# A change to a kernel

A Trainium2 kernel in raw Bass. Each change is traced through the code before it is run; then its result is given, and at the end why.

## The inputs

From the reference program:

~~~python
kernel_name = 'mk_decoder_preln_d2_seqx_r8_962f89'
~~~

The reference program's inputs, by name, type and shape:

~~~text
x: float32 [16, 64, 128]
ctx_1024: float32 [16, 64, 128]
mask_Bx1x1xS2_fk0: float32 [16, 1, 1, 64]
L0_attn_Wq: float32 [128, 128]
L0_attn_Wk: float32 [32, 128]
L0_attn_Wv: float32 [32, 128]
L0_attn_Wp: float32 [128, 128]
L0_attn_q_gain: float32 [16]
L0_xattn_Wq: float32 [128, 128]
L0_xattn_bq: float32 [128]
L0_xattn_Wk: float32 [128, 128]
L0_xattn_bk: float32 [128]
L0_xattn_Wv: float32 [128, 128]
L0_xattn_bv: float32 [128]
L0_xattn_Wo: float32 [128, 128]
L0_xattn_bo: float32 [128]
L0_ffn_gate_w: float32 [128, 8]
L0_ffn_w1: float32 [8, 128, 512]
L0_ffn_w2: float32 [8, 512, 128]
L0_ffn_w3: float32 [8, 128, 512]
L1_attn_Wqk_w: float32 [256, 128]
L1_attn_Wqk_b: float32 [256]
L1_attn_Wv_w: float32 [128, 128]
L1_attn_Wv_b: float32 [128]
L1_attn_Wn_w: float32 [16, 128]
L1_attn_Wn_b: float32 [16]
L1_attn_Wo_w: float32 [128, 128]
L1_attn_Wo_b: float32 [128]
L1_ffn_w1: float32 [128, 512]
L1_ffn_b1: float32 [512]
L1_ffn_w2: float32 [512, 128]
L1_ffn_b2: float32 [128]
~~~

## The kernel

This version passes the check below. Parts that the changes do not touch are left out, as marked.

~~~python
from contextlib import ExitStack
import numpy as np
import concourse.bass as bass
from concourse import mybir
F32 = mybir.dt.float32
BF16 = mybir.dt.bfloat16
I32 = mybir.dt.int32
ALU = mybir.AluOpType
ACT = mybir.ActivationFunctionType
X = mybir.AxisListType.X
P = 128
D = 128
BATCH, SEQ = 16, 64
NT = BATCH * SEQ // P
NQ = NT // 2
H, HD, NG, NR = 16, 8, 4, 4
E, F, FC = 8, 512, 4
# ... lines 18 to 23 stand in the diff
OW = H * AUG
FIX = 256.0
# ... lines 26 to 28 left out
SIZE = (4, 4)
# ... lines 30 to 40 left out
JOBS = [(j[0], int(j[1])) for j in (
    "A0 A1 A3 A2 A4 B0 B1 B3 B2 A7 A6 A5 B4 B7 B5 B6 D0 D2 D1 D3 D4 D5 D7 D6").split()]
# ... lines 43 to 49 stand in the diff
    'rotB': -30, 'route': -300, 'rstd': -100, 'scat': -30, 'scores': 30, 'shift': -10, 'sim': 300, 'stats': -30,
    'take': -100, 'text': 30, 'textin': 30, 'tk': 30, 'tkin': -300, 'tn': -30, 'tnT': -300, 'tnin': -30,
# ... lines 52 to 62 stand in the diff
    def add(name, i, engine, cost, after, bank=None, emptied_by=()):
        st[name, i] = (engine, cost, [a for a in after if a and a[1] >= 0], bank, emptied_by)
    where = {j: n for n, j in enumerate(JOBS)}
    a_jobs, d_jobs = ([n for n, (L, _) in enumerate(JOBS) if L == k] for k in "AD")
    for n, (L, t) in enumerate(JOBS):
        def before(name, n=n):
            return name, n - DEEP
        A, masked = L == "A", L != "D"
# ... lines 71 to 75 left out
        add("front", n, "vector", 1.68 if A else 0.38, [("rstd", n), before("xT"), k >= 4 and ("rotB", a_jobs[k - 4])])
        add("xT", n, "tensor", 0.1, [("front", n), before("proj"), before("projv")], "Mp", [("xTin", n)])
# ... lines 78 to 88 stand in the diff
            add("proj", n, "tensor", 0.45 if L == "B" else 0.9, [("xTin", n), filled], "Qp", [("take", n)])
        if L == "D":
# ... lines 91 to 103 left out
        add("values", n, "tensor", 1.92, [("exps" if masked else "shift", n), L == "D" and ("add", n), A and ("qkvout", n),
                                          L == "B" and ("tvin", t // 2), before("yT")], "Op", [("norm", n)])
# ... lines 106 to 113 left out
    for i in range(4):
        add("tk", i, "tensor", 1.6, [("textin", i // 2 * 2), ("textin", i // 2 * 2 + 1), ("params", 0)], f"FU{i % 2}", [("tkin", i)])
# ... lines 116 to 122 stand in the diff
        add("text", i, "tensor", 0.25, [], "Mp", [("textin", i)])
        add("textin", i, "scalar", 0.42, [("text", i)])
# ... lines 125 to 127 left out
    for q in range(NQ):
# ... lines 129 to 133 left out
        add("logits", q, "tensor", 0.4, [("pTin", q)], "Mp", [("lgcopy", q)])
        add("lgcopy", q, "vector", 0.2, [("logits", q), ("mults", GROUP[2 * q] - 1)])
# ... lines 136 to 145 stand in the diff
        add("gath", i, "pool", 1.0, [("Y", u) for u in range(UNITS) if UNIT[u][0] == GROUP[i // 2]])
    for t in range(NT):
# ... lines 148 to 157 left out
        add("gu", u, "tensor", 0.88, [("xgTin", u // 2), ("W", u // 2)], f"FU{u % 2}", [("gate", u)])
# ... lines 159 to 163 left out
    for p in range(NQ):
# ... lines 165 to 173 left out
        add("got", p, "tensor", 0.45, [("pickin", p)], "Op", [("gadd", p)])
# ... lines 175 to 177 left out
        add("zT", p, "tensor", 0.22, [("znorm", p)], "Qp", [("zTin", p)])
        add("zTin", p, "scalar", 0.42, [("zT", p), ("sim", p)])
# ... lines 180 to 191 stand in the diff
            turn_of[name, i] = name, last[name]
        last[name] = i
# ... lines 194 to 196 left out
def plan():
    st, turn_of = stages()
    followers, path = {}, {}
    for s, (_, _, after, _, _) in st.items():
# ... lines 201 to 213 left out
    order = {e: [] for e in engines}
    ready = {e: [] for e in engines}
    missing = {s: len(st[s][2]) for s in st}
# ... lines 217 to 224 stand in the diff
            empties.setdefault(r, []).append(s)
    def banks(s):
        return ("FU0", "FU1") if st[s][3] == "FU" else (st[s][3],)
    events = [(t, 1, ()) for t in free_at.values()]
    while events:
        now = min(e[0] for e in events)
        for event in sorted(e for e in events if e[0] == now):
            events.remove(event)
            s = event[2]
            if not s:
                continue
            for filler in empties.get(s, ()):
                for bank in banks(filler):
                    full[bank] -= 1
            for f in followers.get(s, ()):
                missing[f] -= 1
                if not missing[f]:
                    ready[st[f][0]].append(f)
# ... lines 243 to 253 stand in the diff
                order[e].append(s)
                waiting.discard(s)
# ... lines 256 to 262 left out
def build(nc, d, out):
    ctx = ExitStack()
    with ctx:
        def sb(name, shape, dt=F32):
            return ctx.enter_context(nc.sbuf_tensor(name, shape, dt))
        def sem(name):
            return ctx.enter_context(nc.semaphore(name))
# ... lines 270 to 278 left out
        text = sb("text", [P, NT, D])
# ... lines 280 to 283 left out
        ident, emask = const(P), const(4)
        causalT, causal_add, causalT_add = const(64), const(64), const(64)
        rope_c, rope_s = const(20, HD), const(20, HD)
        iota8, iota64 = const(E), const(64)
        before_tok, ebase, ltri = const(P), const(E), const(E, E)
        params_a = sb("params_a", [P, d["params_a"].shape[1]])
        param = carve(params_a)
        w_qkv, w_p, gain = param(192), param(D), param(20)
        params = sb("params", [P, d["params"].shape[1]])
# ... lines 293 to 299 left out
        f_w1, f_b1, f_w2, f_b2 = param(F), param(FC), param(FC, D), param(D)
        wbuf = sb("wbuf", [P, WB, WROW])
        identb = sb("identb", [P, P], BF16)
        causal_b, causalT_b = sb("causal_b", [P, 64], BF16), sb("causalT_b", [P, 64], BF16)
# ... lines 304 to 306 left out
        before_b = sb("before_b", [P, P], BF16)
        tern = sb("tern", [P, 320], BF16)
        tq = sb("tq", [P, 320])
        wabs = sb("wabs", [P, 4])
        alphas = sb("alphas", [P, 4])
        inv_alphas = sb("inv_alphas", [P, 4])
        alpha20 = sb("alpha20", [P, 20])
        cgain, sgain = sb("cgain", [P, 20, HD]), sb("sgain", [P, 20, HD])
        e20, ginv = sb("e20", [P, 20]), sb("ginv", [P, 4, 1])
        mask_row = sb("mask_row", [1, NT * P + P])
        shared = sb("keyT", [P, 8 * NT * P])
# ... lines 318 to 322 left out
        rstd = sb("rstd", [P, NT])
        norms, xnorm = sb("norms", [P, NT]), sb("xnorm", [P, NT])
        text_sum = sb("text_sum", [P, NT])
# ... lines 326 to 336 left out
        rms = sb("rms", [P, 2, 2, 20])
# ... lines 338 to 377 left out
        base, hot, kept, zz, chosen = (by_group(n, lambda n, _: [P, 2, n, E]) for n in ("base", "hot", "kept", "zz", "chosen"))
        thr, zsum, slot_f = (by_group(n, lambda n, _: [P, 2, n]) for n in ("thr", "zsum", "slot_f"))
        mult = by_group("mult", lambda n, _: [P, 2, n], shared=False)
        slot, home = (by_group(n, lambda n, _: [P, 2, n], I32, shared=False) for n in ("slot", "home"))
        tied, absl, place = (by_group(n, lambda n, _: [P, n, E]) for n in ("tied", "absl", "place"))
# ... lines 383 to 390 left out
        xzT = sb("xzT", [P, 2, P])
        sim, sim2 = sb("sim", [P, 2, 64]), sb("sim2", [P, 2, 64])
# ... lines 393 to 399 stand in the diff
        quarter = sb("quarter", [P, 1])
        Sp = ctx.enter_context(nc.psum_tensor("Sp", [P, 1024], F32))
        FU = ctx.enter_context(nc.psum_tensor("FU", [P, 2, 512], F32))
        Qp = ctx.enter_context(nc.psum_tensor("Qp", [P, 512], F32))
        Op = ctx.enter_context(nc.psum_tensor("Op", [P, 512], F32))
        Mp = ctx.enter_context(nc.psum_tensor("Mp", [P, 512], F32))
        AC = ctx.enter_context(nc.psum_tensor("AC", [P, 512], F32))
        dma_x, dma_text, dma_const, dma_param_a, dma_param = (sem(n) for n in (
            "x_loaded", "text_loaded", "consts_loaded", "params_a_loaded", "params_loaded"))
        w_loaded, xg_loaded, y_stored = ([sem(f"{n}{i}") for i in range(WB)] for n in ("w_loaded", "xg_loaded", "y_stored"))
# ... lines 410 to 417 stand in the diff
        text_mm, text_in, tn_mm, tn_in = sem("text_mm"), sem("text_in"), sem("tn_mm"), sem("tn_in")
        S = {n: sem("S_" + n) for n in (
            "var_ready rstd_ready xn_ready xT_mm xT_in proj_mm projv_mm turn_mm took scores_mm shifted maxT_mm q_shifted again_mm "
            "exps_ready pv_mm normed quantised yT_mm yT_in out_mm x_updated biased qkv_in rms_ready rms_in rotated added n_in").split()}
# ... lines 422 to 428 stand in the diff
        def nth(n, kinds):
            return sum(k in kinds for k in kind[:n])
# ... lines 431 to 435 left out
        def _(sp):
            sp.dma_start(params_a[:, :], d["params_a"]).then_inc(dma_param_a, 16)
            sp.dma_start(text[:, :, :], d["ctx"].rearrange("(t p) n -> p t n", p=P)).then_inc(dma_text, 16)
# ... lines 439 to 444 stand in the diff
            def weights_in(u):
                g, j = UNIT[u]
                sp.wait_ge(C["tab_ready"], g + 1)
                if u >= WB:
                    sp.wait_ge(C["down_mm"], u - WB + 1)
                row = sp.value_load(tab[g][0:1, 0, j:j + 1], min_val=0, max_val=(E - 1) * P)
                sp.dma_start(wbuf[:, u % WB, :], d["w"][bass.ds(row, P), :]).then_inc(w_loaded[u % WB], 16)
            def rows_in(u):
                g, j = UNIT[u]
                sp.wait_ge(C["tab_ready"], g + 1)
                sp.wait_ge(scattered[g], 16 * 2 * SIZE[g])
                if u >= WB:
                    sp.wait_ge(C["xgT_mm"], u - WB + 1)
                row = sp.value_load(tab[g][0:1, 1, j:j + 1], min_val=0, max_val=E * REGION - P)
                sp.dma_start(xg[:, u % WB, :], d["xg"][g][bass.ds(row, P), :]).then_inc(xg_loaded[u % WB], 16)
# ... lines 460 to 463 left out
            pieces = dict(W=weights_in, X=rows_in, Y=rows_out)
# ... lines 465 to 472 left out
        def _(pool):
# ... lines 474 to 485 left out
            def unit_h(u):
# ... lines 487 to 490 left out
            def rstd_one(n):
# ... lines 492 to 494 left out
            def add_out_bias(n):
                t = tile[n]
                pool.wait_ge(dma_param, 16)
                pool.wait_ge(S["xn_ready"], n + 1)
                nc.gpsimd.tensor_tensor(x[:, t, :], x[:, t, :], b_out[kind[n]], ALU.add).then_inc(S["biased"], 1)
            def scatter(i):
# ... lines 501 to 503 left out
                pool.wait_ge(C["xn_ready"], t // 2 + 1)
                pool.wait_ge(cleared, 16 * NGRP)
                nc.gpsimd.indirect_dma_start(d["xg"][g], bass.IndirectOffsetOnAxis(slot[g][:, k, t - FIRST[g]:t - FIRST[g] + 1], 0),
                                             xall[:, t, :], None).then_inc(scattered[g], 16)
            def gather(i):
# ... lines 509 to 511 left out
                for b in range(WB):
                    pool.wait_ge(y_stored[b], 16 * len(range(b, UNITS_END[g], WB)))
# ... lines 514 to 528 stand in the diff
                power(rms[:, i % 2, 1, :], rms[:, i % 2, 0, :], minus_half).then_inc(S["rms_in"], 1)
            def text_norms(_):
                pool.wait_ge(tsum_ready, 1)
                power(norms[:, :], text_sum[:, :], half_).then_inc(tnorm_ready, 1)
            def rstd_experts(q):
                tt = slice(2 * q, 2 * q + 2)
                pool.wait_ge(C["var_ready"], q + 1)
                power(rstd[:, tt], powed[:, 0, tt], minus_half).then_inc(C["rstd_ready"], 1)
            def powers_match(p):
                tt = slice(2 * p, 2 * p + 2)
                pool.wait_ge(G["var_ready"], p + 1)
                power(rstd[:, tt], powed[:, 0, tt], minus_half)
                power(xnorm[:, tt], powed[:, 1, tt], half_).then_inc(G["powers_ready"], 1)
            def rstd_last(p):
# ... lines 543 to 549 stand in the diff
        @block.tensor
        def _(pe):
            mm, tr = nc.tensor.matmul, nc.tensor.transpose
            reader = {}
            def fill(bank, *readers):
# ... lines 555 to 566 stand in the diff
                    pe.wait_ge(w_loaded[u % WB], 16 * (u // WB + 1))
# ... lines 568 to 583 left out
            def turn_rows(u):
                pe.wait_ge(xg_loaded[u % WB], 16 * (u // WB + 1))
                fill("Mp", (C["xgT_in"], u + 1))
                tr(Mp[:, 0:P], xg[:, u % WB, :], ident).then_inc(C["xgT_mm"], 1)
# ... lines 588 to 594 stand in the diff
                    mm(Mp[:, s_ * E:n], ones_b[:, :], hot_b[g][:, 0:n - s_ * E], start=False, stop=s_ == SIZE[g] - 1,
# ... lines 596 to 600 left out
            def turn_x(n):
                fill("Mp", (S["xT_in"], n + 1))
                pe.wait_ge(S["xn_ready"], n + 1)
# ... lines 604 to 607 left out
                ins.then_inc(S["xT_mm"], 1)
            def project(n):
                L, b = kind[n], n % DEEP
# ... lines 611 to 617 stand in the diff
                fill("Qp", (S["took"], n + 1))
# ... lines 619 to 626 left out
            def project_values(n):
                fill("Mp", (S["added"], nth(n, "D") + 1))
                pe.wait_ge(S["xT_in"], n + 1)
                mm(Mp[:, 0:D + H], xnT[:, n % DEEP, :], w_v["D"], start=True, stop=True).then_inc(S["projv_mm"], 1)
# ... lines 631 to 647 left out
            def turn(n):
# ... lines 649 to 685 left out
            def scores(n):
                L = kind[n]
# ... lines 688 to 793 left out
            def turn_last(p):
                pe.wait_ge(Z["xn_ready"], p + 1)
                turn_two(Qp, "Qp", xz, Z["xT_mm"], (Z["xT_in"], p + 1))
            def hidden(k):
                def piece(p):
                    bank, name = ((Qp, "Qp"), (Mp, "Mp"))[k]
                    fill(name, (Z["h_in"], 2 * p + k + 1))
                    pe.wait_ge(Z["xT_in"], p + 1)
                    for i in range(2):
                        c = 2 * k + i
                        ins = mm(bank[:, 256 * i:256 * i + 256], f_w1[:, c * P:c * P + P],
                                 xzT[:, :, :].rearrange("p t n -> p (t n)"), start=True, stop=True)
                    ins.then_inc(Z["h_mm"], 1)
# ... lines 807 to 823 stand in the diff
                          gu=gate_up, down=down, gT=turn_match, sim=similarity, pickT=turn_pick,
                          got=get_rows, zT=turn_last, zh0=hidden(0), zh1=hidden(1), zout=last_out)
# ... lines 826 to 828 left out
        def _(act):
# ... lines 830 to 851 left out
            def qkv_out(n):
# ... lines 853 to 860 left out
                nc.scalar.activation(vtok[:, i % 4, :, 0:HD], Mp[:, 160:192].rearrange("p (g c) -> p g c", c=HD), ACT.Copy,
                                     scale=gav[:, i % 4, :]).then_inc(S["qkv_in"], 1)
# ... lines 863 to 939 left out
            def match_turned(p):
                act.wait_ge(G["xT_mm"], p + 1)
                if p:
                    act.wait_ge(Z["h_mm"], 2 * p)
                copy_two(xzT[:, :, :], Qp).then_inc(G["xT_in"], 1)
            def pick_turned(p):
# ... lines 946 to 948 left out
                copy_two(pickT[:, :, :], Qp).then_inc(G["pickT_in"], 1)
            def last_turned(p):
                act.wait_ge(Z["xT_mm"], p + 1)
                act.wait_ge(G["sim_mm"], p + 1)
                copy_two(xzT[:, :, :], Qp).then_inc(Z["xT_in"], 1)
            def hidden_out(k):
                def piece(p):
                    act.wait_ge(Z["h_mm"], 2 * p + k + 1)
# ... lines 957 to 981 stand in the diff
        def _(dve):
            v = nc.vector
            count = [0]
            def link(ins):
                count[0] += 1
                ins.then_inc(step, 1)
                dve.wait_ge(step, count[0])
# ... lines 989 to 1005 left out
            parts = ((0, 128), (128, 160), (160, 192))
# ... lines 1007 to 1009 left out
            v.tensor_reduce(wabs[:, 3:4], w_p, X, ALU.add, apply_absolute_value=True).then_inc(wabs_ready, 1)
            def job_stats(n):
# ... lines 1012 to 1016 left out
                moments([t]).then_inc(S["var_ready"], 1)
# ... lines 1018 to 1053 stand in the diff
                if n >= DEEP:
                    dve.wait_ge(S["xT_mm"], n - DEEP + 1)
                if L == "A":
# ... lines 1057 to 1061 left out
                    ins.then_inc(S["xn_ready"], 1)
                else:
                    normalise(xn[:, b, :], t).then_inc(S["xn_ready"], 1)
# ... lines 1065 to 1099 left out
                v.tensor_tensor(vn[:, n % DEEP, :], Mp[:, 0:D + H], b_v["D"], ALU.add).then_inc(S["added"], 1)
# ... lines 1101 to 1160 left out
                    v.tensor_tensor(x[:, t, :], x[:, t, :], (AC if OUT_BANK[L] == "AC" else Op)[:, 0:D], ALU.add)\
                        .then_inc(S["x_updated"], 1)
            def two(t0):
                return x[:, t0:t0 + 2, :].rearrange("p t n -> p (t n)")
            def both(g, a):
                return a.unsqueeze(1).to_broadcast([P, 2, SIZE[g], E])
# ... lines 1167 to 1175 left out
            def route(g):
# ... lines 1177 to 1179 left out
                lg = base[g][:, 0, :, :]
# ... lines 1181 to 1185 left out
            def slots(g):
# ... lines 1187 to 1194 left out
            def table(g):
# ... lines 1196 to 1206 left out
                link(v.tensor_tensor(nth_of[g][:, :], steps, nth_of[g][:, :], ALU.subtract))
                v.tensor_copy(tab[g][:, 0, :], expert[g][:, :])
# ... lines 1209 to 1215 stand in the diff
                link(v.tensor_tensor(place[g][:, :, :], place[g][:, :, :], shift_of[:, :].unsqueeze(1).to_broadcast([P, SIZE[g], E]), ALU.add))
# ... lines 1217 to 1232 stand in the diff
                link(v.tensor_reduce(zsum[g][:, :, :], zz[g][:, :, :, :], X, ALU.add))
                link(v.reciprocal(zsum[g][:, :, :], zsum[g][:, :, :]))
                v.tensor_scalar(mult[g][:, :, :], zsum[g][:, :, :], 0.5, None, ALU.mult).then_inc(C["mult_ready"], 1)
            def combine(t):
# ... lines 1237 to 1243 left out
            def gate(u):
# ... lines 1245 to 1263 left out
                ins.then_inc(G["pick_ready"], 1)
            def nodes(p, k):
# ... lines 1266 to 1309 stand in the diff
                for j in range(2):
                    ins = v.tensor_scalar(xz[:, j, :], text[:, 2 * i + j, :], norms[:, 2 * i + j:2 * i + j + 1], None, ALU.mult)
                ins.then_inc(tn_ready, 1)
            def experts_stats(q):
                dve.wait_ge(S["x_updated"], max(job("B", 2 * q), job("B", 2 * q + 1)) + 1)
                moments([2 * q, 2 * q + 1]).then_inc(C["var_ready"], 1)
            def experts_norm(q):
                dve.wait_ge(C["rstd_ready"], q + 1)
                for t in (2 * q, 2 * q + 1):
                    ins = normalise(xall[:, t, :], t)
                ins.then_inc(C["xn_ready"], 1)
# ... lines 1321 to 1325 left out
            def match_stats(p):
# ... lines 1327 to 1330 left out
            def match_norm(p):
# ... lines 1332 to 1343 left out
                ins.then_inc(G["xn_ready"], 1)
            def add_rows(p):
                dve.wait_ge(G["got_mm"], p + 1)
                v.tensor_tensor(two(2 * p), two(2 * p), Op[:, 0:256], ALU.add).then_inc(G["x_updated"], 1)
                dve.wait_ge(G["x_updated"], p + 1)
                moments([2 * p, 2 * p + 1]).then_inc(Z["var_ready"], 1)
            def last_norm(p):
                dve.wait_ge(Z["rstd_ready"], p + 1)
                dve.wait_ge(G["xT_mm"], p + 1)
                for i in range(2):
                    ins = normalise(xz[:, i, :], 2 * p + i)
                ins.then_inc(Z["xn_ready"], 1)
            pieces = dict(stats=job_stats, front=front, rotA=rotate_a, rotB=rotate_b, add=add_bias, shift=shift, qadd=shift_queries,
# ... lines 1357 to 1363 stand in the diff
            for stage, i in order["vector"]:
                pieces[stage](i)
def layout(a):
    f = np.float32
    order = np.array([4 * (h % 4) + h // 4 for h in range(H)])
    place = np.array([8 * r + 4 * c + e for c in range(2) for r in range(2) for e in range(4)])
    def heads(m, axis, order=order):
        shape = m.shape[:axis] + (H, HD) + m.shape[axis + 1:]
        return np.take(m.reshape(shape), order, axis).reshape(m.shape)
    def slots(m, fill=0.0):
# ... lines 1374 to 1381 left out
    keep = np.arange(64)[None, :] <= at[:, None]
# ... lines 1383 to 1386 left out
    rope_c = np.broadcast_to(np.concatenate([c, c], 1)[:, None], (P, 20, HD))
    rope_s = np.broadcast_to(np.concatenate([s, -s], 1)[:, None], (P, 20, HD))
# ... lines 1389 to 1393 left out
    w_qkv = np.concatenate([heads(a["L0_attn_Wq"].T, 1, order[place]), a["L0_attn_Wk"].T, a["L0_attn_Wv"].T], 1)
    gain = np.concatenate([a["L0_attn_q_gain"][order[place]], np.ones(4, f)])
# ... lines 1396 to 1402 left out
    def split(c):
        return np.stack([np.where(emask[:, e:e + 1] > 0, c, f(0)) for e in range(4)], 2)
    params = [slots(a[n + "Wq"]), slots(a[n + "Wk"]), a[n + "Wv"], a[n + "Wo"]]
# ... lines 1406 to 1437 left out
~~~

## The check

Each version is built for the chip and then run in the instruction-level simulator with its race detector on. The run must end, and the outputs must be finite and agree with the reference within bounds. A version can fail by a data race, a semaphore race, a deadlock, NaN or inf, wrong values, a read of memory that it has not written, or a refusal by the build. The simulator fills memory that was never written with NaN and refuses most reads of bytes that still belong to an earlier tile. The race detector takes semaphore waits and drains, with what follows from them, as order. Queue order serves between TensorE's matmuls and transposes, except in the row-tile case below; on another engine it does not order a compute instruction's write after an earlier compute instruction's read, whatever the distance. It also counts as data races, when nothing orders them, two engines on one PSUM bank and 32-partition quadrant, reads included; two matmuls from different row tiles of one tiling mode into one bank and quadrant; and two Pool instructions in which different Q7 cores both read or both write the same 16 partitions, the cores being counted from each operand's start partition. A wait on an engine's compute instruction covers its earlier compute instructions. Most reads of SBUF or PSUM bytes last written under another tensor's name are refused, padding included.

## Change 1, to the kernel above

~~~diff
--- before.py
+++ after.py
@@ -18,6 +18,8 @@
 SCALE = float(1.0 / np.sqrt(np.float32(HD)))
 MASKED = -1.0e30
 MAGIC = 1.5 * 2.0 ** 23
+GRID256 = 1.5 * 2.0 ** 15
+GRID64 = 1.5 * 2.0 ** 17
 LN_EPS = 1e-5
 RMS_EPS = float(np.finfo(np.float32).eps)
 AUG = HD + 1
@@ -43,7 +45,7 @@
 URGENCY = {
     'W': 10, 'X': -100, 'Y': -100, 'add': 10, 'best': -100, 'bias': 30, 'blend0': -10, 'comb': -30,
     'down': -300, 'exps': 10, 'finish': 300, 'front': -10, 'gT': -100, 'gTin': -100, 'gadd': -300, 'gate': 100,
-    'gath': 100, 'gelu': -300, 'gnorm': 300, 'got': 100, 'gpow': 30, 'gstats': -30, 'gu': -30, 'h': 300,
+    'gath': 100, 'gelu0': -300, 'gelu1': -300, 'gnorm': 300, 'got': 100, 'gpow': 30, 'gstats': -30, 'gu': -30, 'h': 300,
     'ha0': 100, 'ha1': 10, 'lgcopy': -30, 'logits': 300, 'maxT': 300, 'mix': -100, 'mults': -300, 'nexp': -10,
     'norm': 300, 'out': 10, 'pT': 30, 'pTin': -10, 'pad': 100, 'params': -30, 'pickT': 30, 'pickin': 30,
     'proj': 10, 'projv': 300, 'prstd': -100, 'pstats': -300, 'qadd': 30, 'qkvout': 100, 'rank': 30, 'rotA': 10,
@@ -52,11 +54,12 @@
     'tnorm2': 30, 'tp0': 30, 'tp1': 10, 'tpin0': -10, 'tpin1': 10, 'tv': 10, 'tvin': 10, 'update': 300,
     'values': -300, 'xT': 30, 'xTin': -30, 'xgT': 10, 'xgTin': -300, 'yT': 100, 'yTin': -30, 'yq': -300,
     'ysave': -300, 'zT': -30, 'zTin': -30, 'zh0': -100, 'zh1': 10, 'znorm': 30, 'zout': -30, 'zpow': -30,}
-LANDING = {'scat': 2.5, 'gath': 2.6, 'W': 4.6, 'X': 2.0, 'Y': 2.8}
+LANDING = {'scat': 3.0, 'gath': 2.8, 'W': 5.0, 'X': 2.6, 'Y': 4.2}
 AHEAD = 3
 LATENCY = {"tensor": 0.26, "scalar": 0.12, "vector": 0.08, "pool": 0.06, "sp": 0.05}
-WARM = 0.23
-SPARE = ("FU0", "FU1", "AC", "Qp", "Mp", "Op", "Sp")
+WARM = 0.18
+PACE = 0.42
+START = {"vector": 10.3, "scalar": 6.0, "tensor": 9.3, "pool": 8.0, "sp": 14.0}
 OUT_BANK = {"A": "AC", "B": "AC", "D": "Op"}
 def stages():
     st = {}
@@ -78,11 +81,11 @@
         add("xTin", n, "scalar", 0.32, [("xT", n), before("proj"), before("projv")])
         filled = n > 0 and ("turn" if JOBS[n - 1][0] == "A" else "proj", n - 1)
         if A:
-            add("proj", n, "tensor", 0.1, [("xTin", n), k >= 4 and ("values", a_jobs[k - 4])], "Mp", [("qkvout", n)])
+            add("proj", n, "tensor", 0.1, [("xTin", n), ("tern", 0), k >= 4 and ("values", a_jobs[k - 4])], "Mp", [("qkvout", n)])
             add("qkvout", n, "scalar", 0.72, [("proj", n), k >= 2 and ("rotB", a_jobs[k - 2])])
             add("rotA", n, "vector", 0.57, [("qkvout", n)])
             add("rms", n, "pool", 3.58, [("rotA", n)])
-            add("rotB", n, "vector", 1.43, [("rms", n), k >= 2 and ("turn", a_jobs[k - 2])])
+            add("rotB", n, "vector", 1.43, [("rms", n), ("gains", 0), k >= 2 and ("turn", a_jobs[k - 2])])
             add("turn", n, "tensor", 0.35, [("rotB", n), filled], "Qp", [("take", n)])
         else:
             add("bias", n, "pool", 0.45, [("front", n), ("params", 0)])
@@ -116,7 +119,10 @@
         add("tkin", i, "scalar", 2.84, [("tk", i)])
         add("tv", i, "tensor", 0.45, [("textin", i), ("params", 0)], "Mp", [("tvin", i)])
         add("tvin", i, "vector", 0.45, [("tv", i)])
-    add("params", 0, "vector", 0.2, [("front", where["A", 1])])
+    add("tern", 0, "vector", 1.6, [])
+    add("gains", 0, "vector", 0.75, [])
+    add("params", 0, "vector", 0.2, [("front", a_jobs[2])])
+    add("tsum", 0, "vector", 2.55, [])
     add("tnorm", 0, "pool", 1.75, [("tsum", 0)])
     add("tnorm2", 0, "vector", 0.45, [("tnorm", 0)])
     for i in range(NQ):
@@ -136,10 +142,12 @@
     for g in range(NGRP):
         add("route", g, "vector", 2.7, [("lgcopy", (FIRST[g] + SIZE[g]) // 2 - 1), ("rank", g - 1)])
         add("rank", g, "tensor", 0.3, [("route", g)], "Mp", [("slots", g)])
-        add("slots", g, "vector", 1.6, [("rank", g)])
-        add("table", g, "vector", 2.3, [("slots", g)])
-        add("spread", g, "vector", 3.6, [("table", g)])
-        add("zexp", g, "scalar", 0.3, [("spread", g)])
+        add("slots", g, "vector", 1.1, [("rank", g)])
+        add("table", g, "vector", 2.9, [("slots", g)])
+        add("home", g, "vector", 1.7, [("table", g)])
+        add("near", g, "vector", 1.2, [("home", g)])
+        add("kept", g, "vector", 1.6, [("near", g)])
+        add("zexp", g, "scalar", 0.3, [("kept", g)])
         add("mults", g, "vector", 0.95, [("zexp", g)])
     for i in range(2 * NT):
         add("scat", i, "pool", 1.0, [("slots", GROUP[i // 2]), ("pnorm", i // 4)])
@@ -180,12 +188,11 @@
         for k in range(2):
             add(f"zh{k}", p, "tensor", 0.8, [("zTin", p), k == 1 and ("zh0", p)], ("Qp", "Mp")[k], [(f"ha{k}", p)])
             add(f"ha{k}", p, "scalar", 0.88, [(f"zh{k}", p), (f"nodes{k}", p - 1), *((("again", n) for n in range(len(JOBS))) if p == 0 else ()), k == 1 and ("ha0", p)])
-            add(f"nodes{k}", p, "vector", 2.1, [(f"ha{k}", p), (f"blend{k}", p - 1), k == 1 and ("nodes0", p)])
-            add(f"blend{k}", p, "vector", (0.92, 3.1)[k], [(("mix", "gelu")[k], p), ("zout", p - 1)])
-        add("mix", p, "pool", 4.1, [("gelu", p)])
-        add("gelu", p, "scalar", 3.3, [("nodes0", p), ("nodes1", p), ("blend1", p - 1), ("blend0", p - 1)])
+            add(f"nodes{k}", p, "vector", 1.6, [(f"ha{k}", p), (f"blend{k}", p - 1), ("nodes0", p) if k else ("nodes1", p - 1)])
+            add(f"blend{k}", p, "vector", 2.5, [(f"gelu{k}", p), ("zout", p - 1)])
+            add(f"gelu{k}", p, "scalar", (1.9, 1.25)[k], [(f"nodes{k}", p), (f"blend{k}", p - 1), ("gelu0", p) if k else ("gelu1", p - 1)])
         add("zout", p, "tensor", 1.85, [("blend0", p), ("blend1", p)], "Mp", [("finish", p)])
-        add("finish", p, "vector", 1.57, [("zout", p)])
+        add("finish", p, "vector", 1.2, [("zout", p)])
     last, turn_of = {}, {}
     for name, i in sorted(st):
         if name in last:
@@ -217,8 +224,8 @@
     for s in st:
         if not missing[s]:
             ready[st[s][0]].append(s)
-    free_at = {"vector": 12.0, "scalar": 6.0, "tensor": 13.0, "pool": 9.0, "sp": 9.0}
-    full, empties = {}, {}
+    free_at = dict(START)
+    full, empties, fill_at = {}, {}, 0.0
     waiting = set(turn_of.values()) | set(turn_of)
     for s, (_, _, _, bank, emptied_by) in st.items():
         for r in emptied_by:
@@ -243,11 +250,13 @@
         for e in engines:
             can = [s for s in ready[e] if not any(full.get(k) for k in banks(s)) and turn_of.get(s) not in waiting] if free_at[e] <= now else []
             if e == "tensor" and not can and free_at[e] <= now and any(ev[2] for ev in events):
-                spare = [k for k, name in enumerate(SPARE) if not full.get(name)]
-                if spare:
-                    order[e].append(("keep_warm", spare[0]))
-                    free_at[e] = now + WARM
-                    events.append((free_at[e], 1, ()))
+                if now < fill_at:
+                    events.append((fill_at, 1, ()))
+                    continue
+                order[e].append(("keep_warm", 0))
+                free_at[e] = now + WARM
+                fill_at = now + PACE
+                events.append((free_at[e], 1, ()))
             if can:
                 s = max(can, key=lambda c: (urgency[c], c))
                 ready[e].remove(s)
@@ -393,7 +402,7 @@
         best = [sb(f"best{i}", [P, 2]) for i in range(2)]
         pick = sb("pick", [P, 2, P])
         pickT = sb("pickT", [P, 2, P])
-        ha, hi_, hn, g0, g1, hd = (shared[:, 1024 * i:1024 * i + 1024].rearrange("p (k n) -> p k n", k=2) for i in range(6))
+        ha, hi_, hn, g0, g1 = (shared[:, 1024 * i:1024 * i + 1024].rearrange("p (k n) -> p k n", k=2) for i in range(5))
         fo = sb("fo", [P, 2 * D])
         hq = sb("hq", [P, FC, 256])
         b1x = sb("b1x", [P, FC])
@@ -410,8 +419,8 @@
         scattered = [sem(f"scattered{g}") for g in range(NGRP)]
         gathered = [sem(f"gathered{t}") for t in range(NT)]
         stored = sem("stored")
-        before_ready, cleared = sem("before_ready"), sem("cleared")
-        presets, step, pool_step = sem("presets_done"), sem("dve_step"), sem("pool_step")
+        tables_ready, alphas_ready, cleared = sem("tables_ready"), sem("alphas_ready"), sem("cleared")
+        presets, step = sem("presets_done"), sem("dve_step")
         wabs_ready, alpha_mm, tern_ready = sem("wabs_ready"), sem("alpha_mm"), sem("tern_ready")
         tsum_ready, tnorm_ready, tn_ready = sem("tsum_ready"), sem("tnorm_ready"), sem("tn_ready")
         mask_loaded, tk_mm, tk_in, tv_mm, tv_in = (sem(n) for n in ("mask_loaded", "tk_mm", "tk_in", "tv_mm", "tv_in"))
@@ -422,7 +431,8 @@
         C = {n: sem("C_" + n) for n in "var_ready rstd_ready xn_ready xT_mm xT_in logits_mm lg_in hot_ready rank_mm rank_took slot_ready "
              "tab_ready home_ready z_ready zexp_ready mult_ready xgT_mm xgT_in gu_mm u_in gated h_ready down_mm y_saved x_updated".split()}
         G = {n: sem("G_" + n) for n in "var_ready powers_ready xn_ready xT_mm xT_in sim_mm pick_ready pickT_mm pickT_in got_mm x_updated".split()}
-        Z = {n: sem("Z_" + n) for n in "b1_ready var_ready rstd_ready xn_ready xT_mm xT_in h_mm h_in node_ready f_ready gelu_ready mixed hq_ready out_mm fin".split()}
+        Z = {n: sem("Z_" + n) for n in "b1_ready var_ready rstd_ready xn_ready xT_mm xT_in h_mm h_in node_ready f_ready gelu_ready out_mm fin".split()}
+        Z["hq_ready"] = [sem(f"Z_hq_ready{k}") for k in range(2)]
         kind = [L for L, _ in JOBS]
         tile = [t for _, t in JOBS]
         order = plan()
@@ -439,6 +449,7 @@
             sp.dma_start(params[:, :], d["params"]).then_inc(dma_param, 16)
             sp.dma_start(mask_row[:, :], d["mask"]).then_inc(mask_loaded, 16)
             sp.wait_ge(presets, PRESETS)
+            sp.wait_ge(dma_param, 16)
             for g in range(NGRP):
                 sp.dma_start(d["xg"][g].rearrange("(p c r) n -> p c (r n)", p=P, c=2 * max(SIZE)),
                              zeros[:, :].unsqueeze(1).to_broadcast([P, 2 * max(SIZE), 512])).then_inc(cleared, 16)
@@ -514,15 +525,6 @@
                 nc.gpsimd.indirect_dma_start(yr[:, t, k, :], None, d["yg"][g],
                                              bass.IndirectOffsetOnAxis(home[g][:, k, t - FIRST[g]:t - FIRST[g] + 1], 0))\
                     .then_inc(gathered[t], 16)
-            def mix(p):
-                a, b = g0[:, 0, :], g1[:, 0, :]
-                pool.wait_ge(Z["gelu_ready"], 2 * p + 1)
-                pool.wait_ge(Z["f_ready"], 2 * p + 1)
-                nc.gpsimd.tensor_tensor(b, b, a, ALU.subtract).then_inc(pool_step, 1)
-                pool.wait_ge(pool_step, 2 * p + 1)
-                nc.gpsimd.tensor_tensor(b, b, hi_[:, 0, :], ALU.mult).then_inc(pool_step, 1)
-                pool.wait_ge(pool_step, 2 * p + 2)
-                nc.gpsimd.tensor_tensor(b, b, a, ALU.add).then_inc(Z["mixed"], 1)
             def rms_power(n):
                 i = nth(n, "A")
                 pool.wait_ge(S["rms_ready"], i + 1)
@@ -543,7 +545,7 @@
                 tt = slice(2 * p, 2 * p + 2)
                 pool.wait_ge(Z["var_ready"], p + 1)
                 power(rstd[:, tt], powed[:, 0, tt], minus_half).then_inc(Z["rstd_ready"], 1)
-            pieces = dict(h=unit_h, bias=add_out_bias, scat=scatter, gath=gather, mix=mix, rstd=rstd_one, rms=rms_power, tnorm=text_norms, prstd=rstd_experts, gpow=powers_match,
+            pieces = dict(h=unit_h, bias=add_out_bias, scat=scatter, gath=gather, rstd=rstd_one, rms=rms_power, tnorm=text_norms, prstd=rstd_experts, gpow=powers_match,
                           zpow=rstd_last)
             for stage, i in order["pool"]:
                 pieces[stage](i)
@@ -555,12 +557,12 @@
                 for r in reader.get(bank, ()):
                     pe.wait_ge(*r)
                 reader[bank] = readers
-            pe.wait_ge(dma_const, 16)
             pe.wait_ge(presets, PRESETS)
             pe.wait_ge(wabs_ready, 4)
-            fill("Mp", (tern_ready, 2))
+            fill("Mp", (alphas_ready, 1))
             mm(Mp[:, 0:4], ones[:, :], wabs[:, :], start=True, stop=True).then_inc(alpha_mm, 1)
-            pe.wait_ge(tern_ready, 2)
+            pe.wait_ge(dma_const, 16)
+            pe.wait_ge(tables_ready, 1)
             def gate_up(v):
                 u, half = divmod(v, 2)
                 if half == 0:
@@ -588,7 +590,6 @@
             def rank(g):
                 fill("Mp", (C["rank_took"], g + 1))
                 pe.wait_ge(C["hot_ready"], g + 1)
-                pe.wait_ge(before_ready, 1)
                 n = SIZE[g] * E
                 mm(Mp[:, 0:n], before_b[:, :], hot_b[g][:, :], start=True, stop=False, skip_group_check=True)
                 for s_ in range(1, SIZE[g]):
@@ -611,7 +612,7 @@
                 pe.wait_ge(S["xT_in"], n + 1)
                 if L == "A":
                     if n == 0:
-                        pe.wait_ge(tern_ready, 3)
+                        pe.wait_ge(tern_ready, 1)
                     fill("Mp", (S["qkv_in"], nth(n, "A") + 1))
                     mm(Mp[:, 0:192], xintT[:, b, :], tern[:, 0:192], start=True, stop=True).then_inc(S["proj_mm"], 1)
                     return
@@ -807,17 +808,15 @@
                 return piece
             def last_out(p):
                 fill("Mp", (Z["fin"], p + 1))
-                pe.wait_ge(Z["hq_ready"], 2 * p + 2)
+                for k in range(2):
+                    pe.wait_ge(Z["hq_ready"][k], p + 1)
                 for i in range(2):
                     for c in range(FC):
                         ins = mm(Mp[:, P * i:P * i + P], hq[:, c, P * i:P * i + P], f_w2[:, c, :],
                                  start=(c == 0), stop=(c == FC - 1))
                 ins.then_inc(Z["out_mm"], 1)
-            def keep_warm(k):
-                bank = {"FU0": FU[:, 0, :], "FU1": FU[:, 1, :], "AC": AC[:, :], "Qp": Qp[:, :], "Mp": Mp[:, :], "Op": Op[:, :],
-                        "Sp": Sp[:, 0:512]}[SPARE[k]]
-                fill(SPARE[k])
-                mm(bank, identb[:, :], causal_b[:, :].unsqueeze(1).to_broadcast([P, 8, 64]), start=True, stop=True)
+            def keep_warm(_):
+                mm(AC[:, 128:512], identb[:, :], causal_b[:, :].unsqueeze(1).to_broadcast([P, 6, 64]), start=True, stop=True)
             pieces = dict(keep_warm=keep_warm, xT=turn_x, proj=project, turn=turn, scores=scores, maxT=turn_max,
                           again=scores_again, projv=project_values, tk=text_keys, tv=text_values, values=values, yT=turn_y, out=project_out,
                           text=turn_text, tnT=turn_tnorm, pT=turn_quarter, logits=logits, xgT=turn_rows, rank=rank,
@@ -957,25 +956,26 @@
                     act.wait_ge(Z["b1_ready"], 1)
                     act.wait_ge(S["again_mm"], 2 * NT)
                     if p:
-                        act.wait_ge(Z["node_ready"], 2 * p + k - 1)
+                        act.wait_ge(Z["f_ready"], 2 * p + k - 1)
                     for i in range(2):
                         ins = nc.scalar.activation(ha[:, k, 256 * i:256 * i + 256], (Qp, Mp)[k][:, 256 * i:256 * i + 256],
-                                                   ACT.Identity, bias=b1x[:, 2 * k + i:2 * k + i + 1], scale=FIX)
+                                                   ACT.Identity, bias=b1x[:, 2 * k + i:2 * k + i + 1], scale=FIX / 64)
                     ins.then_inc(Z["h_in"], 1)
                 return piece
-            def gelus(p):
-                for k in range(2):
+            def gelus(k):
+                def piece(p):
                     act.wait_ge(Z["node_ready"], 2 * p + k + 1)
                     if p:
-                        act.wait_ge(Z["hq_ready"], 2 * p)
+                        act.wait_ge(Z["hq_ready"][k], p)
                     nc.scalar.activation(g0[:, k, :], hn[:, k, :], ACT.Gelu, scale=0.25)
                     nc.scalar.activation(g1[:, k, :], hn[:, k, :], ACT.Gelu, bias=quarter[:, :], scale=0.25)\
                         .then_inc(Z["gelu_ready"], 1)
+                return piece
             pieces = dict(xTin=x_turned, qkvout=qkv_out, take=take, exps=exps, nexp=decay, tkin=text_keys_in,
                           yTin=y_turned,
                           textin=text_turned, tnin=tnorm_turned, pTin=quarter_turned, zexp=route_exps,
                           xgTin=rows_turned, uo=unit_out, ysave=save_rows, gTin=match_turned, pickin=pick_turned,
-                          zTin=last_turned, ha0=hidden_out(0), ha1=hidden_out(1), gelu=gelus)
+                          zTin=last_turned, ha0=hidden_out(0), ha1=hidden_out(1), gelu0=gelus(0), gelu1=gelus(1))
             for stage, i in order["scalar"]:
                 pieces[stage](i)
         @block.vector
@@ -1018,36 +1018,40 @@
             dve.wait_ge(dma_x, 16)
             for n in range(AHEAD):
                 job_stats(n)
-            dve.wait_ge(dma_text, 16)
-            link(v.tensor_tensor(hq[:, :, :].rearrange("p c n -> p (c n)"), text[:, :, :].rearrange("p t n -> p (t n)"),
-                                 text[:, :, :].rearrange("p t n -> p (t n)"), ALU.mult))
-            v.tensor_reduce(text_sum[:, :], hq[:, :, :].rearrange("p c (a n) -> p (c a) n", n=D), X, ALU.add)\
-                .then_inc(tsum_ready, 1)
-            dve.wait_ge(dma_const, 16)
-            v.tensor_copy(identb[:, :], ident).then_inc(tern_ready, 1)
-            v.tensor_copy(before_b[:, :], before_tok).then_inc(before_ready, 1)
-            v.tensor_copy(causalT_b[:, :], causalT_add)
-            link(v.tensor_copy(causal_b[:, :], causal_add))
-            link(v.tensor_tensor(cgain[:, :, :], rope_c, gain.unsqueeze(2).to_broadcast([P, 20, HD]), ALU.mult))
-            link(v.tensor_tensor(sgain[:, :, :], rope_s, gain.unsqueeze(2).to_broadcast([P, 20, HD]), ALU.mult))
             dve.wait_ge(alpha_mm, 1)
             for i, n in enumerate((128, 32, 32, 128)):
                 ins = v.tensor_scalar(alphas[:, i:i + 1], Mp[:, i:i + 1], 1.0 / (n * D), 1e-8, ALU.mult, ALU.max)
-            ins.then_inc(tern_ready, 1)
+            ins.then_inc(alphas_ready, 1)
+            dve.wait_ge(alphas_ready, 1)
             link(v.memset(alpha20[:, :], 1.0))
             link(v.tensor_scalar(alpha20[:, 0:16], alpha20[:, 0:16], alphas[:, 0:1], None, ALU.mult))
             link(v.tensor_scalar(alpha20[:, 16:20], alpha20[:, 16:20], alphas[:, 1:2], None, ALU.mult))
-            link(v.reciprocal(inv_alphas[:, :], alphas[:, :]))
+            v.reciprocal(inv_alphas[:, :], alphas[:, :])
             link(v.reciprocal(e20[:, :], alpha20[:, :]))
             link(v.tensor_tensor(e20[:, :], e20[:, :], e20[:, :], ALU.mult))
             link(v.tensor_scalar(e20[:, :], e20[:, :], RMS_EPS, None, ALU.mult))
-            for i, (a, b) in enumerate(parts + ((192, 320),)):
-                src = w_qkv[:, a:b] if i < 3 else w_p
-                ins = v.tensor_scalar(tq[:, a:b], src, inv_alphas[:, i:i + 1], 1.0, ALU.mult, ALU.min)
-            link(ins)
-            link(v.tensor_scalar(tq[:, :], tq[:, :], -1.0, MAGIC, ALU.max, ALU.add))
-            v.tensor_scalar(tern[:, :], tq[:, :], MAGIC, None, ALU.subtract).then_inc(tern_ready, 1)
+            dve.wait_ge(dma_const, 16)
+            v.tensor_copy(identb[:, :], ident)
+            v.tensor_copy(before_b[:, :], before_tok)
+            v.tensor_copy(causalT_b[:, :], causalT_add)
+            v.tensor_copy(causal_b[:, :], causal_add).then_inc(tables_ready, 1)
             dve.wait_ge(presets, PRESETS)
+            def ternary(_):
+                for i, (a, b) in enumerate(parts + ((192, 320),)):
+                    src = w_qkv[:, a:b] if i < 3 else w_p
+                    ins = v.tensor_scalar(tq[:, a:b], src, inv_alphas[:, i:i + 1], 1.0, ALU.mult, ALU.min)
+                link(ins)
+                link(v.tensor_scalar(tq[:, :], tq[:, :], -1.0, MAGIC, ALU.max, ALU.add))
+                v.tensor_scalar(tern[:, :], tq[:, :], MAGIC, None, ALU.subtract).then_inc(tern_ready, 1)
+            def gains(_):
+                v.tensor_tensor(cgain[:, :, :], rope_c, gain.unsqueeze(2).to_broadcast([P, 20, HD]), ALU.mult)
+                link(v.tensor_tensor(sgain[:, :, :], rope_s, gain.unsqueeze(2).to_broadcast([P, 20, HD]), ALU.mult))
+            def text_sums(_):
+                dve.wait_ge(dma_text, 16)
+                link(v.tensor_tensor(hq[:, :, :].rearrange("p c n -> p (c n)"), text[:, :, :].rearrange("p t n -> p (t n)"),
+                                     text[:, :, :].rearrange("p t n -> p (t n)"), ALU.mult))
+                v.tensor_reduce(text_sum[:, :], hq[:, :, :].rearrange("p c (a n) -> p (c a) n", n=D), X, ALU.add)\
+                    .then_inc(tsum_ready, 1)
             def front(n):
                 L, t, b = kind[n], tile[n], n % DEEP
                 dve.wait_ge(S["rstd_ready"], n + 1)
@@ -1209,7 +1213,7 @@
                 link(v.scalar_tensor_tensor(nth_of[g][:, :], nth_of[g][:, :], 1.0 / max(SIZE) * P, expert[g][:, :], ALU.mult, ALU.add))
                 v.tensor_scalar(tab[g][:, 1, :], nth_of[g][:, :], float(max(SIZE)), float(E * REGION - P), ALU.mult, ALU.min)\
                     .then_inc(C["tab_ready"], 1)
-            def spread(g):
+            def home_slots(g):
                 dve.wait_ge(C["tab_ready"], g + 1)
                 link(v.tensor_tensor(shift_of[:, :], upto[:, :], tiles_of[:, :], ALU.subtract))
                 link(v.scalar_tensor_tensor(shift_of[:, :], shift_of[:, :], float(P), ebase, ALU.mult, ALU.subtract))
@@ -1217,16 +1221,19 @@
                 link(v.tensor_tensor(chosen[g][:, :, :, :], hot[g][:, :, :, :], both(g, place[g][:, :, :]), ALU.mult))
                 link(v.tensor_reduce(slot_f[g][:, :, :], chosen[g][:, :, :, :], X, ALU.add))
                 v.tensor_copy(home[g][:, :, :], slot_f[g][:, :, :]).then_inc(C["home_ready"], 1)
+            def threshold(g):
+                return thr[g][:, :, :].unsqueeze(3).to_broadcast([P, 2, SIZE[g], E])
+            def near(g):
                 lg = base[g][:, 0, :, :]
                 link(v.scalar_tensor_tensor(absl[g][:, :, :], lg, -1.0, lg, ALU.mult, ALU.max))
-                threshold = thr[g][:, :, :].unsqueeze(3).to_broadcast([P, 2, SIZE[g], E])
-                v.tensor_tensor(zz[g][:, :, :, :], both(g, lg), threshold, ALU.subtract)
-                link(v.tensor_tensor(kept[g][:, :, :, :], both(g, absl[g][:, :, :]), threshold, ALU.max))
+                v.tensor_tensor(zz[g][:, :, :, :], both(g, lg), threshold(g), ALU.subtract)
+                link(v.tensor_tensor(kept[g][:, :, :, :], both(g, absl[g][:, :, :]), threshold(g), ALU.max))
                 link(v.tensor_scalar(kept[g][:, :, :, :], kept[g][:, :, :, :], 1e-30, None, ALU.max))
+            def keep(g):
                 link(v.reciprocal(kept[g][:, :, :, :], kept[g][:, :, :, :]))
                 link(v.tensor_tensor(kept[g][:, :, :, :], kept[g][:, :, :, :], zz[g][:, :, :, :], ALU.mult))
                 link(v.tensor_scalar(kept[g][:, :, :, :], kept[g][:, :, :, :], -2.0 * JITTER, None, ALU.is_ge))
-                v.tensor_tensor(zz[g][:, :, :, :], base[g][:, :, :, :], threshold, ALU.subtract).then_inc(C["z_ready"], 1)
+                v.tensor_tensor(zz[g][:, :, :, :], base[g][:, :, :, :], threshold(g), ALU.subtract).then_inc(C["z_ready"], 1)
             def mults(g):
                 dve.wait_ge(C["zexp_ready"], g + 1)
                 link(v.tensor_tensor(zz[g][:, :, :, :], zz[g][:, :, :, :], kept[g][:, :, :, :], ALU.mult))
@@ -1266,44 +1273,37 @@
                 dve.wait_ge(Z["h_in"], 2 * p + k + 1)
                 if p:
                     dve.wait_ge(Z["gelu_ready"], 2 * p - 1 + k)
-                hi, n_ = hi_[:, k, :], hn[:, k, :]
-                link(v.tensor_scalar(hi, ha[:, k, :], MAGIC, MAGIC, ALU.add, ALU.subtract))
-                link(v.tensor_scalar(n_, hi, 1.0 / 64, -63.0 / 128, ALU.mult, ALU.add))
-                v.tensor_scalar(n_, n_, MAGIC, MAGIC, ALU.add, ALU.subtract).then_inc(Z["node_ready"], 1)
+                f, n_ = hi_[:, k, :], hn[:, k, :]
+                link(v.tensor_scalar(f, ha[:, k, :], GRID64, GRID64 + 0.5, ALU.add, ALU.subtract))
+                v.tensor_scalar(n_, f, MAGIC, MAGIC, ALU.add, ALU.subtract).then_inc(Z["node_ready"], 1)
                 dve.wait_ge(Z["node_ready"], 2 * p + k + 1)
-                v.scalar_tensor_tensor(hi, hi, 1.0 / 64, n_, ALU.mult, ALU.subtract).then_inc(Z["f_ready"], 1)
+                v.scalar_tensor_tensor(f, f, 0.5, n_, ALU.add, ALU.subtract).then_inc(Z["f_ready"], 1)
             def blend(p, k):
-                a, b, h = g0[:, k, :], g1[:, k, :], hd[:, k, :]
+                a, b = g0[:, k, :], g1[:, k, :]
                 if p:
                     dve.wait_ge(Z["out_mm"], p)
-                    dve.wait_ge(Z["hq_ready"], 2 * p)
-                if k == 0:
-                    dve.wait_ge(Z["mixed"], p + 1)
-                else:
-                    dve.wait_ge(Z["gelu_ready"], 2 * p + k + 1)
-                    dve.wait_ge(Z["f_ready"], 2 * p + k + 1)
-                    link(v.tensor_tensor(b, b, a, ALU.subtract))
-                    link(v.tensor_tensor(b, b, hi_[:, k, :], ALU.mult))
-                    link(v.tensor_tensor(b, b, a, ALU.add))
-                link(v.tensor_scalar(h, b, FIX, MAGIC, ALU.mult, ALU.add))
-                v.tensor_scalar(hq[:, 2 * k:2 * k + 2, :].rearrange("p c n -> p (c n)"), h, MAGIC, 1.0 / FIX,
-                                ALU.subtract, ALU.mult).then_inc(Z["hq_ready"], 1)
+                dve.wait_ge(Z["gelu_ready"], 2 * p + k + 1)
+                dve.wait_ge(Z["f_ready"], 2 * p + k + 1)
+                link(v.tensor_tensor(b, b, a, ALU.subtract))
+                link(v.tensor_tensor(b, b, hi_[:, k, :], ALU.mult))
+                link(v.tensor_tensor(b, b, a, ALU.add))
+                v.tensor_scalar(hq[:, 2 * k:2 * k + 2, :].rearrange("p c n -> p (c n)"), b, GRID256, GRID256,
+                                ALU.add, ALU.subtract).then_inc(Z["hq_ready"][k], 1)
             def finish(p):
                 dve.wait_ge(Z["out_mm"], p + 1)
                 if p:
                     dve.wait_ge(Z["fin"], p)
                 link(v.tensor_tensor(fo[:, :].rearrange("p (t n) -> p t n", t=2), Mp[:, 0:256].rearrange("p (t n) -> p t n", t=2),
                                      f_b2.unsqueeze(1).to_broadcast([P, 2, D]), ALU.add))
-                link(v.tensor_scalar(fo[:, :], fo[:, :], FIX, MAGIC, ALU.mult, ALU.add))
-                link(v.tensor_scalar(fo[:, :], fo[:, :], MAGIC, 1.0 / FIX, ALU.subtract, ALU.mult))
-                v.tensor_tensor(two(2 * p), two(2 * p), fo[:, :], ALU.add).then_inc(Z["fin"], 1)
+                link(v.tensor_scalar(fo[:, :], fo[:, :], GRID256, None, ALU.add))
+                v.scalar_tensor_tensor(two(2 * p), fo[:, :], GRID256, two(2 * p), ALU.subtract, ALU.add).then_inc(Z["fin"], 1)
             def text_inverse(_):
                 dve.wait_ge(tnorm_ready, 1)
                 link(v.tensor_scalar(norms[:, :], norms[:, :], 1e-12, None, ALU.max))
                 link(v.reciprocal(norms[:, :], norms[:, :]))
             def with_params(_):
                 dve.wait_ge(dma_param, 16)
-                v.tensor_scalar(b1x[:, :], f_b1, FIX, None, ALU.mult).then_inc(Z["b1_ready"], 1)
+                v.tensor_scalar(b1x[:, :], f_b1, FIX / 64, None, ALU.mult).then_inc(Z["b1_ready"], 1)
             def text_normalised(i):
                 if i:
                     dve.wait_ge(tn_mm, i)
@@ -1357,7 +1357,7 @@
                           tvin=text_values_in,
                           norm=norm, update=update, tnorm2=text_inverse, params=with_params,
                           tn=text_normalised, pstats=experts_stats, pnorm=experts_norm, lgcopy=logits_out, route=route, slots=slots, table=table, yq=quantise_y,
-                          spread=spread, mults=mults, gate=gate, comb=combine, gstats=match_stats, gnorm=match_norm,
+                          home=home_slots, near=near, kept=keep, tern=ternary, gains=gains, tsum=text_sums, mults=mults, gate=gate, comb=combine, gstats=match_stats, gnorm=match_norm,
                           best=best_row, gadd=add_rows, znorm=last_norm, nodes0=lambda p: nodes(p, 0),
                           nodes1=lambda p: nodes(p, 1), blend0=lambda p: blend(p, 0), blend1=lambda p: blend(p, 1),
                           finish=finish)
~~~

### Trace

**1. Hunks in order.**
- GRID256 and GRID64 are added.
- URGENCY splits `gelu` into `gelu0` and `gelu1`. LANDING, WARM, PACE and START retime the plan. `SPARE` is removed.
- `proj` (A jobs) depends on `("tern", 0)` and `rotB` on `("gains", 0)`. New vector stages are `tern`, `gains`, `tsum`, `home`, `near` and `kept`. `mix` goes.
- The planner emits `("keep_warm", 0)` with no look at full banks.
- `hd` goes. Semaphores `before_ready` and `pool_step` go, and `tables_ready` and `alphas_ready` are added. `hq_ready` becomes two semaphores.
- SP waits `dma_param` before clearing `xg`. Pool loses `mix`.
- PE start-up waits change, and `tern_ready` is now met at 1.
- `keep_warm` always writes `AC[:, 128:512]` and has no `fill`.
- ACT: `hidden_out` and `gelus` change. DVE: the prologue is split and the `nodes`, `blend` and `finish` arithmetic changes.

**2. Start-up on PE and DVE.** Could the alpha matmul read unloaded data? It reads `ones` and `wabs` after `presets` and `wabs_ready` 4. It does not read the constants, so moving `dma_const` later is harmless. DVE waits `alpha_mm` 1 and reads Mp[:, 0:4] in four instructions; the fourth increments `alphas_ready`. `fill("Mp", (alphas_ready, 1))` makes the next Mp filler wait for it, and a wait covers earlier instructions of that engine. DVE itself waits `alphas_ready` 1 before reading `alphas`. The unlinked `reciprocal(inv_alphas)` precedes a linked reciprocal of e20, so that later wait covers it.

**3. Tables.** `identb`, `before_b`, `causalT_b` and `causal_b` are written in order, and the last increments `tables_ready`. PE waits `tables_ready` 1 before its ordered stages. `rank` losing `before_ready` is therefore covered, as are the operands of `keep_warm`. `tern` is written once with `tern_ready` 1, and PE waits 1 at n = 0, the A0 job. Later readers of `tern` follow that wait in PE's own queue.

**4. gains and tsum.** `cgain` is unlinked, but the link on `sgain` follows it. `rotB` depends on `gains` in the plan, so the vector order places it after. `text_sums` uses `hq` as scratch; the product is linked before the reduce, and the reduce increments `tsum_ready`. The first `hq` write in `blend` comes long after, with many later DVE waits between. Does a missing URGENCY name break the plan? `slots` and `table` have no key in the printed alphabetical list either; the lookup itself is left out.

**5. ha, nodes and the arithmetic.** ACT writes 4·h, since FIX / 64 = 4. GRID64 = 1.5·2^17 has a spacing of 2^(17−23) = 1/64, so `ha` is rounded to 1/64, the same grid as before. GRID64 + 0.5 is representable, and f = value − 0.5. Can a tie on rounding f give a wrong node? At value 3, f = 2.5 rounds to 2, and the fraction is 2.5 + 0.5 − 2 = 1. The blend then gives g1, which is GELU at node 3. At value 2, f = 1.5 rounds to 2 with fraction 0, giving g0 at node 2. Interpolation is continuous, so both are right. GRID256 spacing is 2^(15−23) = 1/256, matching FIX = 256. `b1x` is scaled by the same 4.

**6. Counts in the last phase.**
- `hidden_out` at p = 1, k = 0 waits `f_ready` 1; nodes0(0) made it 1 after its read of `ha`. At p = 3, k = 1 it waits 6, and nodes1(2) is the sixth.
- `nodes` at p = 1, k = 1 waits `gelu_ready` 2, which is gelu1(0). The new planner dependencies keep both chains alternating.
- `gelus` at p waits `hq_ready[k]` ≥ p, so blend k of p−1 has finished with g0 and g1.
- `last_out` waits `p + 1` on both, and `blend` waits `out_mm` p before rewriting `hq`.
- In `finish`, `fin` p precedes rewriting `fo`.

No wait on `mixed` or `pool_step` survives in a printed line.

**7. keep_warm and bank AC.** Before, the body held `fill(SPARE[k])`, which made PE wait for the recorded readers of the chosen bank, and the plan chose only a bank that was not full. Now the code is:
`mm(AC[:, 128:512], identb[:, :], causal_b..., start=True, stop=True)`
with no wait. Is AC otherwise used? `OUT_BANK = {"A": "AC", "B": "AC", "D": "Op"}` is unchanged, and `update` executes `v.tensor_tensor(x[:, t, :], x[:, t, :], (AC if OUT_BANK[L] == "AC" else Op)[:, 0:D], ALU.add)`. DVE thus reads AC columns 0:128 for all 16 A and B jobs. The write covers columns 128:512 of the same 2 KiB bank, on all 128 partitions. Disjoint columns do not help: the Trainium skill's PSUM page states that a different address in the same bank and quadrant still collides.

**8. Is a filler ordered with the read?** Take job 0, A0. PE finishes `out`, and DVE waits `out_mm` and reads AC. If PE then has no ready stage, the planner appends `("keep_warm", 0)` subject only to PACE 0.42. That matmul follows `out` in PE's queue and waits for nothing. DVE's `out_mm` wait covers `out`, not the later filler. Nothing makes the filler wait for `x_updated` unless an intervening PE stage happens to wait on a consequence of it. The next `fill("AC", ...)` may be several microseconds away, at the next A or B `out`.

**9. Could the plan keep fillers out of every such window?** The condition `not can and free_at[e] <= now and any(ev[2] for ev in events)` asks nothing about `full["AC"]`. Sixteen windows exist, PE idles while ScalarE, VectorE and Pool work (`rms` alone costs 3.58), and fillers are spaced at 0.42. A later filler in a window may be ordered by another stage's wait, but it would have to hold for all of them. The exact order depends on left-out planner lines, yet avoidance in every window is improbable.

**10. Accumulation side effect.** `start=True` clears AC's written bits while an `out` group is complete, and its data stay. If `out` is one stage, the filler never falls inside its group. No wrong value arises from that.

**11. Weighing.** The GELU rewrite, the start-up split and the semaphore counts close. The unguarded write into AC beside the DVE reads of AC does not close. The forecast is a PSUM bank race between a `keep_warm` matmul and an `update` read; no deadlock or wrong value is expected ahead of it.

Verdict before the run: it fails with a data race (chance of passing: 8 in 100).

### Result

The version failed with a data race.

~~~text
PsumBankConflict: PSUM bank conflict (core 0): Activation READ(AC) and the earlier PE WRITE(AC) both use PSUM bank 7, partitions 0-31, and nothing orders them: the earlier instruction is PE instruction #309 and engine Activation is only synchronized with PE instructions through #304.
Prior Instruction I-2064 :  PE Matmult out=[dt.float32@AC_set+128:[[512, 128], [1, 384]]] in=[dt.bfloat16@causal_b_set:[[64, 128], [0, 6], [1, 64]], dt.bfloat16@identb_set:[[128, 128], [1, 128]]] start_tensor_calc=True stop_tensor_calc=True tile_size=(128, 128) tile_position=(0, 0) 
Current Instruction I-5399 : ACT Activation wait:S[S_yT_mm]>=2 out=[dt.bfloat16@yintT_set+128:[[384, 128], [1, 128]]] in=[dt.float32@AC_set:[[512, 128], [1, 128]], -12582912, 1, 0] func=ActivationFunctionType.Copy  update:S[S_yT_in]++1
~~~

## Trying a fix

Steps 7 and 8 found it. The unfenced `keep_warm` write to `AC[:, 128:512]` is PE #309; ACT's wait `S_yT_mm>=2` reaches only #304. The reader is ACT's copy of `AC` columns 0:128 into `yintT`, not `update`. Needed: the full-bank test and `fill("AC")`.

~~~diff
--- before.py
+++ after.py
@@ -251,4 +251,6 @@
             can = [s for s in ready[e] if not any(full.get(k) for k in banks(s)) and turn_of.get(s) not in waiting] if free_at[e] <= now else []
             if e == "tensor" and not can and free_at[e] <= now and any(ev[2] for ev in events):
+                if full.get("AC"):
+                    continue
                 if now < fill_at:
                     events.append((fill_at, 1, ()))
@@ -817,4 +819,5 @@
                 ins.then_inc(Z["out_mm"], 1)
             def keep_warm(_):
+                fill("AC")
                 mm(AC[:, 128:512], identb[:, :], causal_b[:, :].unsqueeze(1).to_broadcast([P, 6, 64]), start=True, stop=True)
             pieces = dict(keep_warm=keep_warm, xT=turn_x, proj=project, turn=turn, scores=scores, maxT=turn_max,
~~~

The plan now emits no filler between a stage that fills AC and its emptying stage, and `fill("AC")` makes PE wait for the recorded ACT or DVE reader. A wait alone could deadlock; the plan test prevents that. The plain `continue` leaves time to advance by pending stage events. Left-out AC users and the new stage order remain the risk, with a pass more likely than not. Chance of passing: 77 in 100.

The patched version passed the check.

The pass confirms that the unordered filler was the fault, and the patch cures it (not run on a chip). It gives up fillers while the plan shows AC full. Neither hunk was tested alone, so the forecast's "A wait alone could deadlock; the plan test prevents that" rests partly on left-out planner lines and is unproven. That the plan marks AC full at each stage that fills it, and that each such stage records its reader through `fill`, also stands in left-out lines; the pass agrees with it. The printed lines show no second filler to mend.

## Why change 1 failed

The Trainium skill's PSUM page gives the rule: two engines must be kept apart by bank and 32-partition quadrant, reads included, so disjoint columns do not help. A wait covers PE's queue only up to the instruction it counted, and a filler queued later stays outside. Before the change, `if not full.get(name)` and `fill(SPARE[k])` protected the bank.

A chip would be exposed too (not run): the page says such an overlap raises `PSUM_COLLISION` and mostly gives the reader wrong data. Whether it strikes depends on timing.

The trace in hindsight. Steps 7 and 8 decided it, with an unguarded filler in AC beside reads of columns 0:128. Step 11 is false in "a `keep_warm` matmul and an `update` read": the reported reader is Activation. Step 9 is false in "Sixteen windows exist": sixteen counts only the `update` reads of the A and B jobs, and the message adds an Activation read of AC after `yT`. The `yT` lines are left out, so step 7 could not list them. Step 8 placed the next `fill("AC", ...)` "at the next A or B `out`"; since a `yT` result also lands in AC, the next job's `yT` likely fills the bank first. Steps 8 and 9 guessed at the order that partly printed planner code produces, and the result settles that a filler does land in a window. The counts in step 6 and the grids in step 5 recompute correctly, and the patched version keeps that arithmetic.

To carry over. When a filler matmul loses its wait or is pinned to one PSUM bank, list every other engine's reads and writes of that bank in the 32-partition quadrants that the filler writes, whatever the columns, and see that a wait orders each of them before or after the filler.
